# A change to a kernel

A Trainium2 kernel in Tile. Each change is traced through the code before it is run; then its result is given, and at the end why.

## The inputs

From the reference program:

~~~python
kernel_name = 'mk_conv_attn_hybrid_d2_conv_nchw128_f0d9c6'
~~~

The reference program's inputs, by name, type and shape:

~~~text
x: float32 [4, 128, 64, 64]
L0_conv_Wq: float32 [64, 128]
L0_conv_sq: float32 [64]
L0_conv_bq: float32 [64]
L0_conv_Wk: float32 [64, 128]
L0_conv_sk: float32 [64]
L0_conv_bk: float32 [64]
L0_conv_Wvg: float32 [256, 128]
L0_conv_svg: float32 [256]
L0_conv_bvg: float32 [256]
L0_conv_Wp: float32 [128, 128]
L0_conv_sp: float32 [128]
L0_conv_bp: float32 [128]
L1_attn_W: float32 [128, 128]
L1_attn_b: float32 [128]
L1_ffn_W: float32 [128, 128]
L1_ffn_V: float32 [128, 128]
L1_ffn_gamma: float32 [128]
L1_ffn_beta: float32 [128]
~~~

## The kernel

This version passes the check below.

~~~python
from collections import deque
from contextlib import ExitStack
import concourse.bass as bass
import concourse.tile as tile
from concourse import mybir
from concourse.masks import make_identity
from concourse._compat import with_exitstack
F32 = mybir.dt.float32
I32 = mybir.dt.int32
AF = mybir.ActivationFunctionType
ALU = mybir.AluOpType
AX = mybir.AxisListType
PSUM = bass.MemoryType.PSUM
DRAM = bass.MemoryType.DRAM
P = 128
B, C, N = 4, 128, 4096
DQ = 64
SCALE = DQ ** -0.5
GROUP = 4
NT = N // P
EPS_GN, EPS_LN, EPS_BN = 1e-5, 1e-5, 1e-5
QB = 512
NB = N // QB
NQ = QB // P
PAIRS = NT // 2
LAG = 2
SHIFT = 48.0
L, W = 32, 16
G = N // L
GB = QB // L
DEN_LO, DEN_HI = 2.0**-60, 2.0**100
TOL = 2.0**-18
SQ, BQ, SK, BK, SG, BG, GAMMA, BETA = range(8)
@with_exitstack
def conv_attn_hybrid_kernel(
    ctx: ExitStack,
    tc: tile.TileContext,
    x: bass.AP,
    wts: bass.AP,
    cols: bass.AP,
    rows: bass.AP,
    out: bass.AP,
):
    nc = tc.nc
    const = ctx.enter_context(tc.tile_pool(name="const", bufs=1))
    dram = ctx.enter_context(tc.tile_pool(name="dram", bufs=1, space=DRAM))
    t_d = dram.tile([B, NB, P, NQ, C], F32, name="t_d")
    t2_d = dram.tile([B, C, N], F32, name="t2_d")
    wx_d = dram.tile([B, C, N], F32, name="wx_d")
    w = const.tile([P, 8 * P], F32, name="w")
    nc.sync.dma_start(w, wts)
    w_q, w_k, w_v, w_g, w_p, w_a, w_f, v_t = (w[:, bass.ts(i, P)] for i in range(8))
    par = const.tile([P, 8], F32, name="par")
    nc.sync.dma_start(par, cols)
    bpc = const.tile([P, 1], F32, name="bpc")
    nc.sync.dma_start(bpc, rows[3:4, :].rearrange("a p -> p a"))
    bc = const.tile([P, 4, P], F32, name="bc")
    for i in range(4):
        nc.sync.dma_start(bc[:, i, :], rows[i, :].partition_broadcast(P))
    def col(i):
        return par[:, i : i + 1]
    ident = const.tile([P, P], F32, name="ident")
    make_identity(nc, ident)
    gavg = const.tile([P, P], F32, name="gavg")
    nc.gpsimd.memset(gavg, 1.0 / GROUP)
    gview = gavg.rearrange("p (g c) -> p g c", c=GROUP)
    nc.gpsimd.affine_select(
        out=gview, in_=gview, compare_op=ALU.is_ge, fill=0.0, base=0,
        pattern=[[-GROUP, P // GROUP], [0, GROUP]], channel_multiplier=1,
    )
    nc.gpsimd.affine_select(
        out=gview, in_=gview, compare_op=ALU.is_ge, fill=0.0, base=GROUP - 1,
        pattern=[[GROUP, P // GROUP], [0, GROUP]], channel_multiplier=-1,
    )
    mhalf = const.tile([P, NQ], F32, name="mhalf")
    nc.gpsimd.memset(mhalf, -0.5)
    ones = const.tile([P, 1], F32, name="ones")
    nc.gpsimd.memset(ones, 1.0)
    shift = const.tile([P, 1], F32, name="shift")
    nc.gpsimd.memset(shift, -SHIFT)
    w_vs = const.tile([P, P], F32, name="w_vs")
    nc.vector.tensor_mul(w_vs, w_v, bc[:, 0, :])
    w_ps = const.tile([P, P], F32, name="w_ps")
    nc.vector.tensor_mul(w_ps, w_p, bc[:, 2, :])
    def inv_sqrt(dst, var, eps):
        n = dst.shape[1]
        nc.gpsimd.tensor_scalar(dst, var, eps, None, ALU.add)
        nc.gpsimd.tensor_tensor(dst, dst, mhalf[:, :n], ALU.pow)
    par_ok = const.tile([P, 4], F32, name="par_ok")
    fast(
        tc, x, out, t_d, t2_d,
        dict(q=w_q, k=w_k, vs=w_vs, g=w_g, ps=w_ps, a=w_a, f=w_f, vt=v_t),
        col, par, bpc, bc, ident, gavg, ones, shift, inv_sqrt, par_ok,
    )
    with ExitStack() as st:
        ps = st.enter_context(tc.tile_pool(name="ps_f", bufs=1, space=PSUM))
        bad = const.tile([1, 1], I32, name="bad")
        n_ok = ps.tile([1, 1], F32, tag="f", name="n_ok")
        nc.tensor.matmul(n_ok, lhsT=par_ok[:, 0:1], rhs=ones, start=True, stop=True)
        nc.vector.tensor_scalar(bad, n_ok, P - 0.5, None, ALU.is_lt)
    again = nc.values_load(bad[0:1, 0:1], min_val=0, max_val=1, skip_runtime_bounds_check_because="a comparison gives 0 or 1")
    with tc.If(again > 0):
        general(
            tc, x, out, t2_d, wx_d,
            (w_q, w_k, w_vs, w_g, w_ps, w_a, w_f, v_t),
            col, par, bc, ident, gavg, inv_sqrt,
        )
def fast(
    tc, x, out, t_d, t2_d, wt, col, par, bpc, bc, ident, gavg, ones, shift, inv_sqrt, par_ok
):
    nc = tc.nc
    keep_ctx = ExitStack()
    keep = keep_ctx.enter_context(tc.tile_pool(name="keep", bufs=1))
    wxs = keep.tile([P, L, B, G], F32, name="wxs")
    bn_st = keep.tile([P, B * NB, 6], F32, name="bn_st")
    den_all = keep.tile([P, 2 * B * NT], F32, name="den_all")
    with ExitStack() as st:
        big = st.enter_context(tc.tile_pool(name="big", bufs=1))
        ep = st.enter_context(tc.tile_pool(name="ep", bufs=5))
        accp = st.enter_context(tc.tile_pool(name="accp", bufs=1))
        work = st.enter_context(tc.tile_pool(name="work", bufs=1))
        stat = st.enter_context(tc.tile_pool(name="stat", bufs=4))
        ps_s = st.enter_context(tc.tile_pool(name="ps_s", bufs=3, space=PSUM))
        ps_o = st.enter_context(tc.tile_pool(name="ps_o", bufs=1, space=PSUM))
        ps_m = st.enter_context(tc.tile_pool(name="ps_m", bufs=1, space=PSUM))
        pending: deque = deque()
        def flush():
            while pending:
                pending.popleft()()
        def attention(score_mm, bias, scale, v, key_tile, finish):
            fifo: deque = deque()
            o = None
            def weigh():
                nonlocal o
                n, p, e, acc = fifo.popleft()
                if p == 0:
                    o = ps_o.tile([P, QB], F32, tag="o", name="o")
                for h in range(2):
                    nc.tensor.matmul(
                        o, lhsT=v[:, key_tile(p, h), :], rhs=e[:, h, :],
                        start=(p == 0 and h == 0), stop=(p == PAIRS - 1 and h == 1),
                    )
                if p == PAIRS - 1:
                    finish(n, o, acc)
            for n in range(NB):
                acc = first = None
                for p in range(PAIRS):
                    ps = ps_s.tile([P, 2, QB], F32, tag="s", name="ps")
                    for h in range(2):
                        lhsT, rhs = score_mm(n, p, h)
                        nc.tensor.matmul(ps[:, h, :], lhsT=lhsT, rhs=rhs, start=True, stop=True)
                    e = ep.tile([P, 2, QB], F32, tag="e", name="e")
                    if bias is None:
                        nc.scalar.activation(e, ps, AF.Exp, scale=scale)
                    else:
                        nc.scalar.activation(e, ps, AF.Exp, bias=bias, scale=scale)
                    if p == 0:
                        first = e
                    elif p == 1:
                        acc = accp.tile([P, 2, QB], F32, tag="acc", name="acc", bufs=2)
                        nc.vector.tensor_tensor(acc, first, e, ALU.add)
                    else:
                        nc.vector.tensor_tensor(acc, acc, e, ALU.add)
                    fifo.append((n, p, e, acc))
                    if len(fifo) > LAG:
                        weigh()
                    if p % 2 == 0 and pending:
                        pending.popleft()()
            while fifo:
                weigh()
        def denominators(acc, at, rinv):
            m = ps_m.tile([P, NQ], F32, tag="m", name="md")
            for j in range(NQ):
                for h in range(2):
                    nc.tensor.matmul(
                        m[:, j : j + 1], lhsT=acc[:, h, bass.ts(j, P)], rhs=ones,
                        start=(h == 0), stop=(h == 1),
                    )
            den = den_all[:, at : at + NQ]
            nc.vector.tensor_copy(den, m)
            nc.vector.reciprocal(rinv, den)
        def layernorm(src, dst):
            mv = stat.tile([P, NQ, 2], F32, tag="mv", name="mv")
            rstd = stat.tile([P, NQ], F32, tag="rstd", name="rstd")
            for j in range(NQ):
                s6 = stat.tile([P, 6], F32, tag="s6", name="s6")
                nc.vector.bn_stats(s6, src[:, j, :])
                nc.vector.bn_aggr(mv[:, j, :], s6)
            inv_sqrt(rstd, mv[:, :, 1], EPS_LN)
            for j in range(NQ):
                nc.vector.tensor_scalar(
                    dst[:, j, :], src[:, j, :], mv[:, j, 0:1], rstd[:, j : j + 1],
                    ALU.subtract, ALU.mult,
                )
        def group_norm(b):
            xg = big.tile([P, N], F32, tag="xg", name="xg")
            for i in range(4):
                nc.sync.dma_start(xg[:, bass.ts(i, N // 4)], x[b, :, bass.ts(i, N // 4)])
            mv = stat.tile([P, 2], F32, tag="gmv", name="gmv")
            dev = stat.tile([P, 3], F32, tag="gdev", name="gdev")
            s6 = stat.tile([P, 8, 6], F32, tag="gs6", name="gs6", bufs=1)
            for i in range(8):
                nc.vector.bn_stats(s6[:, i, :], xg[:, bass.ts(i, 512)])
            nc.vector.bn_aggr(mv, s6.rearrange("p a b -> p (a b)"))
            m = ps_m.tile([P, 1], F32, tag="m", name="gm")
            nc.tensor.matmul(m, lhsT=gavg, rhs=mv[:, 0:1], start=True, stop=True)
            nc.vector.tensor_copy(dev[:, 0:1], m)
            nc.vector.tensor_sub(dev[:, 1:2], mv[:, 0:1], dev[:, 0:1])
            nc.vector.scalar_tensor_tensor(
                dev[:, 1:2], dev[:, 1:2], dev[:, 1:2], mv[:, 1:2], ALU.mult, ALU.add
            )
            m = ps_m.tile([P, 1], F32, tag="m", name="gv")
            nc.tensor.matmul(m, lhsT=gavg, rhs=dev[:, 1:2], start=True, stop=True)
            nc.vector.tensor_copy(dev[:, 2:3], m)
            inv_sqrt(dev[:, 2:3], dev[:, 2:3], EPS_GN)
            for i in range(4):
                xs = xg[:, bass.ts(i, N // 4)]
                nc.vector.tensor_scalar(
                    xs, xs, dev[:, 0:1], dev[:, 2:3], ALU.subtract, ALU.mult
                )
            return xg
        def project(xg):
            q = big.tile([P, N], F32, tag="q", name="q")
            k = big.tile([P, N // 2], F32, tag="k", name="k")
            v = big.tile([P, NT, P], F32, tag="v", name="v")
            for ch in range(N // 512):
                cs = bass.ts(ch, 512)
                ps = ps_s.tile([P, 2, 512], F32, tag="s", name="pqk")
                nc.tensor.matmul(ps[:, 0, :], lhsT=wt["q"], rhs=xg[:, cs], start=True, stop=True)
                nc.tensor.matmul(ps[:, 1, :], lhsT=wt["k"], rhs=xg[:, cs], start=True, stop=True)
                nc.vector.tensor_scalar(
                    q[:, cs], ps[:, 0, :], col(SQ), col(BQ), ALU.mult, ALU.add
                )
                h = slice(0, DQ) if ch < 4 else slice(DQ, P)
                nc.vector.tensor_scalar(
                    k[h, bass.ts(ch % 4, 512)], ps[h, 1, :], par[h, SK : SK + 1],
                    par[h, BK : BK + 1], ALU.mult, ALU.add,
                )
                pv = ps_s.tile([P, 2, 512], F32, tag="s", name="pvg")
                for i in range(4):
                    nc.tensor.matmul(
                        pv[:, 0, bass.ts(i, P)], lhsT=xg[:, bass.ts(4 * ch + i, P)], rhs=wt["vs"],
                        start=True, stop=True,
                    )
                nc.tensor.matmul(pv[:, 1, :], lhsT=wt["g"], rhs=xg[:, cs], start=True, stop=True)
                vc = v[:, bass.ts(ch, 4), :]
                nc.vector.tensor_tensor(
                    vc, pv[:, 0, :].rearrange("p (i c) -> p i c", c=P),
                    bc[:, 1:2, :].to_broadcast([P, 4, P]), ALU.add,
                )
                nc.scalar.activation(vc, vc, AF.Sigmoid)
                nc.scalar.activation(
                    xg[:, cs], pv[:, 1, :], AF.Sigmoid, bias=col(BG), scale=col(SG)
                )
                if pending:
                    pending.popleft()()
            return q, k, v
        def layer0(b, gate, q, k, v):
            h = big.tile([P, NT, C], F32, tag="h", name="h")
            qt = big.tile([P, N], F32, tag="qt", name="qt")
            def score_mm(n, p, half):
                r = bass.ts(half, DQ)
                return k[r, bass.ts(p, P)], q[r, bass.ts(n, QB)]
            def key_tile(p, half):
                return p + half * PAIRS
            def finish(n, o, acc):
                cs, ts = bass.ts(n, QB), bass.ts(n, NQ)
                og = work.tile([P, QB], F32, tag="og", name="og")
                nc.vector.tensor_tensor(og, o, gate[:, cs], ALU.mult)
                rinv = stat.tile([P, NQ], F32, tag="rinv", name="rinv")
                xb = work.tile([P, QB], F32, tag="xb", name="xb", bufs=2)
                t = work.tile([P, NQ, C], F32, tag="t", name="t", bufs=2)
                ht = work.tile([P, QB], F32, tag="th", name="ht")
                nc.sync.dma_start(xb, x[b, :, cs])
                nc.gpsimd.tensor_scalar(xb, xb, bpc, None, ALU.add)
                def sums():
                    denominators(acc, b * NT + n * NQ, rinv)
                def residual():
                    m = ps_m.tile([P, NQ, P], F32, tag="m", name="mx")
                    for j in range(NQ):
                        nc.tensor.transpose(m[:, j, :], xb[:, bass.ts(j, P)], ident)
                    nc.scalar.copy(t, m)
                def tokens():
                    m = ps_m.tile([P, NQ, P], F32, tag="m", name="mt")
                    for j in range(NQ):
                        nc.tensor.matmul(
                            m[:, j, :], lhsT=og[:, bass.ts(j, P)], rhs=wt["ps"],
                            start=True, stop=True,
                        )
                    for j in range(NQ):
                        nc.vector.scalar_tensor_tensor(
                            t[:, j, :], m[:, j, :], rinv[:, j : j + 1], t[:, j, :],
                            ALU.mult, ALU.add,
                        )
                    nc.sync.dma_start(t_d[b, n], t)
                    layernorm(t, h[:, ts, :])
                def turn():
                    m = ps_m.tile([P, QB], F32, tag="m", name="mh")
                    for j in range(NQ):
                        nc.tensor.transpose(m[:, bass.ts(j, P)], h[:, n * NQ + j, :], ident)
                    nc.scalar.copy(ht, m)
                def queries():
                    m = ps_m.tile([P, QB], F32, tag="m", name="mq")
                    nc.tensor.matmul(m, lhsT=wt["a"], rhs=ht, start=True, stop=True)
                    nc.scalar.copy(qt[:, cs], m)
                pending.extend([sums, residual, tokens, turn, queries])
            attention(score_mm, None, SCALE, v, key_tile, finish)
            return h, qt
        def layer1(b, h, qt):
            def score_mm(n, p, half):
                return qt[:, bass.ts(2 * p + half, P)], qt[:, bass.ts(n, QB)]
            def key_tile(p, half):
                return 2 * p + half
            def finish(n, o, acc):
                cs = bass.ts(n, QB)
                og = work.tile([P, QB], F32, tag="og", name="oa")
                nc.vector.tensor_copy(og, o)
                rinv = stat.tile([P, NQ], F32, tag="rinv", name="rinv")
                t = work.tile([P, NQ, C], F32, tag="t", name="t1", bufs=2)
                h2 = work.tile([P, NQ, C], F32, tag="h2", name="h2")
                th = work.tile([P, QB], F32, tag="th", name="th")
                nc.sync.dma_start(t, t_d[b, n])
                def sums():
                    denominators(acc, (B + b) * NT + n * NQ, rinv)
                def tokens():
                    m = ps_m.tile([P, NQ, P], F32, tag="m", name="mt")
                    for j in range(NQ):
                        nc.tensor.transpose(m[:, j, :], og[:, bass.ts(j, P)], ident)
                    for j in range(NQ):
                        nc.vector.scalar_tensor_tensor(
                            t[:, j, :], m[:, j, :], rinv[:, j : j + 1], t[:, j, :],
                            ALU.mult, ALU.add,
                        )
                    layernorm(t, h2)
                def result():
                    m = ps_m.tile([P, QB], F32, tag="m", name="mr")
                    for j in range(NQ):
                        nc.tensor.transpose(m[:, bass.ts(j, P)], t[:, j, :], ident)
                    t2 = work.tile([P, QB], F32, tag="xb", name="t2", bufs=2)
                    nc.scalar.copy(t2, m)
                    nc.sync.dma_start(t2_d[b, :, cs], t2)
                def turn():
                    m = ps_m.tile([P, QB], F32, tag="m", name="mh")
                    for j in range(NQ):
                        nc.tensor.transpose(m[:, bass.ts(j, P)], h2[:, j, :], ident)
                    nc.scalar.copy(th, m)
                def inputs():
                    m = ps_m.tile([P, QB], F32, tag="m", name="mw")
                    nc.tensor.matmul(m, lhsT=wt["f"], rhs=th, start=True, stop=True)
                    nc.vector.bn_stats(bn_st[:, b * NB + n, :], m)
                    nc.vector.tensor_copy(
                        wxs[:, :, b, bass.ts(n, GB)], m.rearrange("p (g i) -> p i g", i=L)
                    )
                pending.extend([sums, tokens, result, turn, inputs])
            attention(score_mm, shift, 1.0, h, key_tile, finish)
        for b in range(B):
            xg = group_norm(b)
            q, k, v = project(xg)
            flush()
            h, qt = layer0(b, xg, q, k, v)
            flush()
            layer1(b, h, qt)
        flush()
        ok = stat.tile([P, 2, 2 * B * NT], F32, tag="ok", name="ok", bufs=1)
        nc.vector.tensor_scalar(ok[:, 0, :], den_all, DEN_LO, None, ALU.is_ge)
        nc.vector.tensor_scalar(ok[:, 1, :], den_all, DEN_HI, None, ALU.is_le)
        nc.vector.tensor_reduce(par_ok[:, 1:2], ok.rearrange("p a b -> p (a b)"), AX.X, ALU.min)
    with ExitStack() as st:
        scan = st.enter_context(tc.tile_pool(name="scan", bufs=1))
        ps_r = st.enter_context(tc.tile_pool(name="ps_r", bufs=3, space=PSUM))
        t2 = scan.tile([P, B, N], F32, name="t2s")
        for b in range(B):
            nc.sync.dma_start(t2[:, b, :], t2_d[b])
        y = scan.tile([P, L, B, G], F32, name="y")
        state = scan.tile([P, B, G + 1], F32, name="state")
        nc.gpsimd.memset(state[:, :, 0:1], 0.0)
        mv = scan.tile([P, 2], F32, name="bn_mv")
        nc.vector.bn_aggr(mv, bn_st.rearrange("p a b -> p (a b)"))
        gain = scan.tile([P, 1], F32, name="gain")
        inv_sqrt(gain, mv[:, 1:2], EPS_BN)
        nc.vector.tensor_mul(gain, gain, col(GAMMA))
        bias = scan.tile([P, 1], F32, name="bias")
        nc.vector.tensor_mul(bias, mv[:, 0:1], gain)
        nc.vector.tensor_sub(bias, col(BETA), bias)
        dgain = scan.tile([P, P], F32, name="dgain")
        nc.vector.tensor_scalar(dgain, ident, gain, None, ALU.mult)
        HB = B // 2
        prev = [None, None]
        def step(i, outs, befores, first):
            for s in range(2):
                bs = slice(s * HB, (s + 1) * HB)
                ps = ps_r.tile([P, HB, G], F32, tag=f"r{s}", name="ps_r")
                nc.tensor.matmul(
                    ps, lhsT=dgain, rhs=wxs[:, i, bs, :], start=True, stop=first,
                    skip_group_check=True,
                )
                if not first:
                    nc.tensor.matmul(
                        ps, lhsT=wt["vt"], rhs=befores(bs), start=False, stop=True,
                        skip_group_check=True,
                    )
                nc.scalar.activation(outs(bs), ps, AF.Sigmoid, bias=bias)
        for i in range(L - W, L):
            if i == L - 1:
                outs = lambda bs: state[:, bs, 1:]
            else:
                outs = lambda bs, i=i: y[:, i, bs, :]
            step(i, outs, lambda bs, i=i: y[:, i - 1, bs, :], i == L - W)
        for i in range(L):
            if i == 0:
                befores = lambda bs: state[:, bs, :G]
            else:
                befores = lambda bs, i=i: y[:, i - 1, bs, :]
            step(i, lambda bs, i=i: y[:, i, bs, :], befores, False)
            if i % 4 == 3:
                for b in range(B):
                    to = t2[:, b, :].rearrange("p (g i) -> p i g", i=L)[:, i - 3 : i + 1, :]
                    nc.vector.tensor_tensor(to, to, y[:, i - 3 : i + 1, b, :], ALU.add)
                    if i == L - 1:
                        nc.sync.dma_start(out[b], t2[:, b, :])
        gap = y[:, 0, :, : G - 1]
        nc.vector.tensor_sub(gap, state[:, :, 1:G], y[:, L - 1, :, : G - 1])
        nc.vector.tensor_mul(gap, gap, gap)
        nc.vector.tensor_scalar(gap, gap, TOL * TOL, None, ALU.is_le)
        nc.vector.tensor_reduce(par_ok[:, 2:3], gap, AX.XY, ALU.min)
        nc.vector.tensor_mul(par_ok[:, 0:1], par_ok[:, 1:2], par_ok[:, 2:3])
    keep_ctx.close()
def general(tc, x, out, t2_d, wx_d, weights, col, par, bc, ident, gavg, inv_sqrt):
    nc = tc.nc
    w_q, w_k, w_vs, w_g, w_ps, w_a, w_f, v_t = weights
    QB = 256
    NQ = QB // P
    NB = N // QB
    KC = 1024
    NC = N // KC
    CS = 256
    LS = 128
    ctx = ExitStack()
    keep = ctx.enter_context(tc.tile_pool(name="gkeep", bufs=1))
    bn_st = keep.tile([P, B * NB, 6], F32, name="gbn_st")
    with ExitStack() as st:
        big = st.enter_context(tc.tile_pool(name="g_big", bufs=1))
        pp = st.enter_context(tc.tile_pool(name="g_pp", bufs=14))
        ptp = st.enter_context(tc.tile_pool(name="g_ptp", bufs=3))
        work = st.enter_context(tc.tile_pool(name="g_work", bufs=2))
        stat = st.enter_context(tc.tile_pool(name="g_stat", bufs=8))
        ps_s = st.enter_context(tc.tile_pool(name="g_ps_s", bufs=2, space=PSUM))
        ps_t = st.enter_context(tc.tile_pool(name="g_ps_t", bufs=2, space=PSUM))
        ps_o = st.enter_context(tc.tile_pool(name="g_ps_o", bufs=1, space=PSUM))
        ps_m = st.enter_context(tc.tile_pool(name="g_ps_m", bufs=1, space=PSUM))
        pending: deque = deque()
        def pop():
            if pending:
                pending.popleft()()
        def flush():
            while pending:
                pop()
        def attention(score_mm, scale, v, key_tile, finish):
            def scores(n, s):
                mx = stat.tile([P, NC], F32, tag="mx", name="mx")
                ls = stat.tile([P, NC], F32, tag="ls", name="ls")
                chunks = []
                for c in range(NC):
                    ps = ps_s.tile([P, 2, 512], F32, tag="s", name="ps")
                    for half in range(2):
                        lhsT, rhs = score_mm(n * NQ + s, c, half)
                        nc.tensor.matmul(ps[:, half, :], lhsT=lhsT, rhs=rhs, start=True, stop=True)
                    p = pp.tile([P, KC], F32, tag="p", name="p")
                    nc.vector.tensor_scalar(
                        p, ps.rearrange("p a b -> p (a b)"), scale, None, ALU.mult, ALU.max,
                        accum_out=mx[:, c : c + 1],
                    )
                    chunks.append(p)
                    pop()
                nmax = stat.tile([P, 1], F32, tag="nmax", name="nmax")
                nc.vector.tensor_reduce(nmax, mx, AX.X, ALU.max, negate=True)
                for c in range(NC):
                    nc.scalar.activation(
                        chunks[c], chunks[c], AF.Exp, bias=nmax, accum_out=ls[:, c : c + 1]
                    )
                rinv = stat.tile([P, 1], F32, tag="rinv", name="rinv")
                nc.vector.tensor_reduce(rinv, ls, AX.X, ALU.add)
                nc.vector.reciprocal(rinv, rinv)
                return chunks, rinv
            def weigh(o, probs, s, alone):
                pairs = [(c, j) for c in (2 * s, 2 * s + 1) for j in range(0, KC // P, 2)]
                ready: deque = deque()
                def products():
                    c, j, pt = ready.popleft()
                    for i in range(2):
                        nc.tensor.matmul(
                            o, lhsT=v[:, key_tile(c, j + i), :], rhs=pt[:, i, :],
                            start=(c == 0 and j + i == 0),
                            stop=(c == NC - 1 and j + i == KC // P - 1),
                        )
                for m, (c, j) in enumerate(pairs):
                    tp = ps_t.tile([P, 2, QB], F32, tag="t", name="tp")
                    for i in range(2):
                        for q in range(NQ):
                            nc.tensor.transpose(
                                tp[:, i, bass.ts(q, P)], probs[q][c][:, bass.ts(j + i, P)], ident
                            )
                    pt = ptp.tile([P, 2, QB], F32, tag="pt", name="pt")
                    if m % 2:
                        nc.scalar.copy(pt, tp)
                    else:
                        nc.vector.tensor_copy(pt, tp)
                    ready.append((c, j, pt))
                    if len(ready) > 1:
                        products()
                    if alone and m % 3 == 2:
                        pop()
                while ready:
                    products()
            before = None
            for n in range(NB + 1):
                now = []
                for s in range(NQ):
                    if n < NB:
                        now.append(scores(n, s))
                    if before is not None:
                        if s == 0:
                            o = ps_o.tile([P, QB], F32, tag="o", name="o")
                        weigh(o, [b[0] for b in before], s, n == NB)
                if before is not None:
                    finish(n - 1, o, [b[1] for b in before])
                before = now
        def layernorm(src, dst):
            mv = stat.tile([P, NQ, 2], F32, tag="mv", name="mv")
            rstd = stat.tile([P, NQ], F32, tag="rstd", name="rstd")
            for j in range(NQ):
                s6 = stat.tile([P, 6], F32, tag="s6", name="s6")
                nc.vector.bn_stats(s6, src[:, j, :])
                nc.vector.bn_aggr(mv[:, j, :], s6)
            inv_sqrt(rstd, mv[:, :, 1], EPS_LN)
            for j in range(NQ):
                nc.vector.tensor_scalar(
                    dst[:, j, :], src[:, j, :], mv[:, j, 0:1], rstd[:, j : j + 1],
                    ALU.subtract, ALU.mult,
                )
        def group_norm(b):
            xb = big.tile([P, N], F32, tag="x", name="xb")
            for i in range(2):
                nc.sync.dma_start(xb[:, bass.ts(i, N // 2)], x[b, :, bass.ts(i, N // 2)])
            xg = big.tile([P, N], F32, tag="xg", name="xg")
            mv = stat.tile([P, 2], F32, tag="gmv", name="gmv")
            dev = stat.tile([P, 3], F32, tag="gdev", name="gdev")
            def stats():
                s6 = stat.tile([P, 8, 6], F32, tag="gs6", name="gs6", bufs=1)
                for i in range(8):
                    nc.vector.bn_stats(s6[:, i, :], xb[:, bass.ts(i, 512)])
                nc.vector.bn_aggr(mv, s6.rearrange("p a b -> p (a b)"))
            def mean():
                m = ps_m.tile([P, 1], F32, tag="m", name="gm")
                nc.tensor.matmul(m, lhsT=gavg, rhs=mv[:, 0:1], start=True, stop=True)
                nc.vector.tensor_copy(dev[:, 0:1], m)
                nc.vector.tensor_sub(dev[:, 1:2], mv[:, 0:1], dev[:, 0:1])
                nc.vector.scalar_tensor_tensor(
                    dev[:, 1:2], dev[:, 1:2], dev[:, 1:2], mv[:, 1:2], ALU.mult, ALU.add
                )
            def normalise():
                m = ps_m.tile([P, 1], F32, tag="m", name="gv")
                nc.tensor.matmul(m, lhsT=gavg, rhs=dev[:, 1:2], start=True, stop=True)
                nc.vector.tensor_copy(dev[:, 2:3], m)
                inv_sqrt(dev[:, 2:3], dev[:, 2:3], EPS_GN)
                nc.vector.tensor_scalar(
                    xg, xb, dev[:, 0:1], dev[:, 2:3], ALU.subtract, ALU.mult
                )
            return xb, xg, [stats, mean, normalise]
        def project(xg):
            q = big.tile([P, N], F32, tag="q", name="q")
            k = big.tile([P, N // 2], F32, tag="k", name="k")
            v = big.tile([P, NT, P], F32, tag="v", name="v")
            for ch in range(N // 512):
                cs = bass.ts(ch, 512)
                ps = ps_s.tile([P, 2, 512], F32, tag="s", name="pqk")
                nc.tensor.matmul(ps[:, 0, :], lhsT=w_q, rhs=xg[:, cs], start=True, stop=True)
                nc.tensor.matmul(ps[:, 1, :], lhsT=w_k, rhs=xg[:, cs], start=True, stop=True)
                nc.vector.tensor_scalar(
                    q[:, cs], ps[:, 0, :], col(SQ), col(BQ), ALU.mult, ALU.add
                )
                h = slice(0, DQ) if ch < 4 else slice(DQ, P)
                nc.vector.tensor_scalar(
                    k[h, bass.ts(ch % 4, 512)], ps[h, 1, :], par[h, SK : SK + 1],
                    par[h, BK : BK + 1], ALU.mult, ALU.add,
                )
                pv = ps_s.tile([P, 2, 512], F32, tag="s", name="pvg")
                for i in range(4):
                    nc.tensor.matmul(
                        pv[:, 0, bass.ts(i, P)], lhsT=xg[:, bass.ts(4 * ch + i, P)], rhs=w_vs,
                        start=True, stop=True,
                    )
                nc.tensor.matmul(pv[:, 1, :], lhsT=w_g, rhs=xg[:, cs], start=True, stop=True)
                vc = v[:, bass.ts(ch, 4), :]
                nc.vector.tensor_tensor(
                    vc, pv[:, 0, :].rearrange("p (i c) -> p i c", c=P),
                    bc[:, 1:2, :].to_broadcast([P, 4, P]), ALU.add,
                )
                nc.scalar.activation(vc, vc, AF.Sigmoid)
                nc.scalar.activation(
                    xg[:, cs], pv[:, 1, :], AF.Sigmoid, bias=col(BG), scale=col(SG)
                )
                pop()
            return q, k, v
        def layer0(xb, gate, q, k, v):
            t = big.tile([P, NT, C], F32, tag="t", name="t")
            h = big.tile([P, NT, C], F32, tag="h", name="h")
            qt = big.tile([P, N], F32, tag="qt", name="qt")
            def score_mm(i, c, half):
                r = bass.ts(half, DQ)
                return q[r, bass.ts(i, P)], k[r, bass.ts(c, 512)]
            def key_tile(c, j):
                return (c + 4 * (j // 4)) * 4 + j % 4
            def finish(n, o, rinv):
                cs, ts = bass.ts(n, QB), bass.ts(n, NQ)
                og = work.tile([P, QB], F32, tag="og", name="og")
                nc.vector.tensor_tensor(og, o, gate[:, cs], ALU.mult)
                def tokens():
                    m = ps_m.tile([P, 2 * NQ, P], F32, tag="m", name="mt")
                    for j in range(NQ):
                        nc.tensor.transpose(m[:, j, :], xb[:, bass.ts(n * NQ + j, P)], ident)
                    for j in range(NQ):
                        nc.tensor.matmul(
                            m[:, NQ + j, :], lhsT=og[:, bass.ts(j, P)], rhs=w_ps,
                            start=True, stop=True,
                        )
                    nc.vector.tensor_tensor(
                        t[:, ts, :], m[:, :NQ, :], bc[:, 3:4, :].to_broadcast([P, NQ, P]), ALU.add
                    )
                    for j in range(NQ):
                        tj = t[:, n * NQ + j, :]
                        nc.vector.scalar_tensor_tensor(
                            tj, m[:, NQ + j, :], rinv[j], tj, ALU.mult, ALU.add
                        )
                    layernorm(t[:, ts, :], h[:, ts, :])
                ht = work.tile([P, QB], F32, tag="ht", name="ht")
                def turn():
                    m = ps_m.tile([P, QB], F32, tag="m", name="mh")
                    for j in range(NQ):
                        nc.tensor.transpose(m[:, bass.ts(j, P)], h[:, n * NQ + j, :], ident)
                    nc.scalar.copy(ht, m)
                def queries():
                    m = ps_m.tile([P, QB], F32, tag="m", name="mq")
                    nc.tensor.matmul(m, lhsT=w_a, rhs=ht, start=True, stop=True)
                    nc.vector.tensor_copy(qt[:, cs], m)
                pending.extend([tokens, turn, queries])
            attention(score_mm, SCALE, v, key_tile, finish)
            return t, h, qt
        def layer1(b, t, h, qt):
            def score_mm(i, c, half):
                return qt[:, bass.ts(i, P)], qt[:, bass.ts(2 * c + half, 512)]
            def key_tile(c, j):
                return c * (KC // P) + j
            def finish(n, o, rinv):
                cs, ts = bass.ts(n, QB), bass.ts(n, NQ)
                og = work.tile([P, QB], F32, tag="og", name="oa")
                nc.vector.tensor_copy(og, o)
                h2 = work.tile([P, NQ, C], F32, tag="h2", name="h2")
                th = work.tile([P, 2, QB], F32, tag="th", name="th")
                def tokens():
                    m = ps_m.tile([P, NQ, P], F32, tag="m", name="mt")
                    for j in range(NQ):
                        nc.tensor.transpose(m[:, j, :], og[:, bass.ts(j, P)], ident)
                    for j in range(NQ):
                        tj = t[:, n * NQ + j, :]
                        nc.vector.scalar_tensor_tensor(
                            tj, m[:, j, :], rinv[j], tj, ALU.mult, ALU.add
                        )
                    layernorm(t[:, ts, :], h2)
                def turn():
                    m = ps_m.tile([P, 2, QB], F32, tag="m", name="mh")
                    for j in range(NQ):
                        nc.tensor.transpose(m[:, 0, bass.ts(j, P)], t[:, n * NQ + j, :], ident)
                        nc.tensor.transpose(m[:, 1, bass.ts(j, P)], h2[:, j, :], ident)
                    nc.scalar.copy(th, m)
                    nc.sync.dma_start(t2_d[b, :, cs], th[:, 0, :])
                def inputs():
                    m = ps_m.tile([P, QB], F32, tag="m", name="mw")
                    nc.tensor.matmul(m, lhsT=w_f, rhs=th[:, 1, :], start=True, stop=True)
                    wx = work.tile([P, QB], F32, tag="wx", name="wx")
                    nc.vector.tensor_copy(wx, m)
                    nc.vector.bn_stats(bn_st[:, b * NB + n, :], wx)
                    nc.sync.dma_start(wx_d[b, :, cs], wx)
                pending.extend([tokens, turn, inputs])
            attention(score_mm, 1.0, h, key_tile, finish)
        xb, xg, steps = group_norm(0)
        pending.extend(steps)
        flush()
        for b in range(B):
            q, k, v = project(xg)
            flush()
            t, h, qt = layer0(xb, xg, q, k, v)
            if b + 1 < B:
                xb, xg, steps = group_norm(b + 1)
                pending.extend(steps)
            layer1(b, t, h, qt)
        flush()
    scan = ctx.enter_context(tc.tile_pool(name="g_scan", bufs=2))
    ps_r = ctx.enter_context(tc.tile_pool(name="g_ps_r", bufs=2, space=PSUM))
    mv = keep.tile([P, 2], F32, name="gbn_mv")
    nc.vector.bn_aggr(mv, bn_st.rearrange("p a b -> p (a b)"))
    gain = keep.tile([P, 1], F32, name="ggain")
    inv_sqrt(gain, mv[:, 1:2], EPS_BN)
    nc.vector.tensor_mul(gain, gain, col(GAMMA))
    last = None
    for ck in range(N // CS):
        cs = bass.ts(ck, CS)
        wx = scan.tile([P, B, CS], F32, tag="wx", name="wxc")
        nc.sync.dma_start(wx, wx_d[:, :, cs].rearrange("b h n -> h b n"))
        t2 = scan.tile([P, B, CS], F32, tag="t2", name="t2c")
        nc.sync.dma_start(t2, t2_d[:, :, cs].rearrange("b h n -> h b n"))
        wn = scan.tile([P, CS, B], F32, tag="wn", name="wn")
        nc.vector.tensor_scalar(
            wn.rearrange("p n b -> p b n"), wx, mv[:, 0:1], gain, ALU.subtract, ALU.mult
        )
        nc.vector.tensor_scalar(wn, wn, col(BETA), None, ALU.add)
        y = scan.tile([P, CS, B], F32, tag="y", name="y")
        for part in range(CS // LS):
            ps = ps_r.tile([P, LS, B], F32, tag="r", name="ps_r")
            nc.tensor.matmul(
                ps, lhsT=ident, rhs=wn[:, bass.ts(part, LS), :], start=True, stop=False,
                skip_group_check=True,
            )
            for i in range(LS):
                if last is not None:
                    nc.tensor.matmul(
                        ps[:, i, :], lhsT=v_t, rhs=last, start=False, stop=(i == LS - 1),
                        skip_group_check=True,
                    )
                last = y[:, part * LS + i, :]
                nc.scalar.activation(last, ps[:, i, :], AF.Sigmoid)
        nc.vector.tensor_tensor(t2, t2, y.rearrange("p n b -> p b n"), ALU.add)
        nc.sync.dma_start(out[:, :, cs].rearrange("b h n -> h b n"), t2)
    ctx.close()
def kernel(**inputs):
    import numpy as _np
    import concourse.bacc as _bacc
    import concourse.tile as _tile
    from concourse import mybir as _mybir
    from concourse.bass_utils import run_bass_kernel_spmd as _run
    g = {k: _np.asarray(v) for k, v in inputs.items()}
    c0 = {k[len("L0_conv_"):]: v for k, v in g.items() if k.startswith("L0_conv_")}
    mid = c0["Wvg"].shape[0] // 2
    wts = _np.concatenate(
        [
            c0["Wq"].T, c0["Wq"].T, c0["Wk"].T, c0["Wk"].T,
            c0["Wvg"].T, c0["Wp"].T, g["L1_attn_W"], g["L1_ffn_W"].T, g["L1_ffn_V"].T,
        ],
        axis=1,
    )
    cols = _np.stack(
        [
            _np.concatenate([c0["sq"], c0["sq"]]), _np.concatenate([c0["bq"], c0["bq"]]),
            _np.concatenate([c0["sk"], c0["sk"]]), _np.concatenate([c0["bk"], c0["bk"]]),
            c0["svg"][mid:], c0["bvg"][mid:], g["L1_ffn_gamma"], g["L1_ffn_beta"],
        ],
        axis=1,
    )
    rows = _np.stack([c0["svg"][:mid], c0["bvg"][:mid], c0["sp"], c0["bp"]])
    shape = g["x"].shape
    given = {"x": g["x"].reshape(B, C, N), "wts": wts, "cols": cols, "rows": rows}
    nc = _bacc.Bacc("TRN2", target_bir_lowering=False, num_devices=1)
    arrays, args = {}, []
    for name, a in given.items():
        a = _np.ascontiguousarray(a)
        arrays[f"in_{name}_dram"] = a
        args.append(nc.dram_tensor(f"in_{name}_dram", a.shape, _mybir.dt.from_np(a.dtype), kind="ExternalInput").ap())
    args.append(nc.dram_tensor("out_0_dram", (B, C, N), F32, kind="ExternalOutput").ap())
    with _tile.TileContext(nc) as tc:
        conv_attn_hybrid_kernel(tc, *args)
    r = _run(nc, [arrays], core_ids=[0])
    return r.results[0]["out_0_dram"].reshape(shape)
~~~

## The check

Each version is built for the chip and then run in the instruction-level simulator with its race detector on. The run must end, and the outputs must be finite and agree with the reference within bounds. A version can fail by a data race, a semaphore race, a deadlock, NaN or inf, wrong values, a read of memory that it has not written, or a refusal by the build. The simulator fills memory that was never written with NaN and refuses most reads of bytes that still belong to an earlier tile. Tile gives a tile its slot at its first write; tiles of one tag take their slots in the order in which the code first writes them, while other ready work may be reordered; a deadlock over slots is found when the kernel is built. The race detector takes semaphore waits and drains, with what follows from them, as order. Queue order serves between TensorE's matmuls and transposes, except in the row-tile case below; on another engine it does not order a compute instruction's write after an earlier compute instruction's read, whatever the distance. It also counts as data races, when nothing orders them, two engines on one PSUM bank and 32-partition quadrant, reads included; two matmuls from different row tiles of one tiling mode into one bank and quadrant; and two Pool instructions in which different Q7 cores both read or both write the same 16 partitions, the cores being counted from each operand's start partition. A wait on an engine's compute instruction covers its earlier compute instructions. Most reads of SBUF or PSUM bytes last written under another tensor's name are refused, padding included.

## Change 1, to the kernel above

~~~diff
--- before.py
+++ after.py
@@ -120,8 +120,8 @@
         accp = st.enter_context(tc.tile_pool(name="accp", bufs=1))
         work = st.enter_context(tc.tile_pool(name="work", bufs=1))
         stat = st.enter_context(tc.tile_pool(name="stat", bufs=4))
-        ps_s = st.enter_context(tc.tile_pool(name="ps_s", bufs=3, space=PSUM))
-        ps_o = st.enter_context(tc.tile_pool(name="ps_o", bufs=1, space=PSUM))
+        ps_s = st.enter_context(tc.tile_pool(name="ps_s", bufs=2, space=PSUM))
+        ps_o = st.enter_context(tc.tile_pool(name="ps_o", bufs=3, space=PSUM))
         ps_m = st.enter_context(tc.tile_pool(name="ps_m", bufs=1, space=PSUM))
         pending: deque = deque()
         def flush():
@@ -307,22 +307,67 @@
             attention(score_mm, None, SCALE, v, key_tile, finish)
             return h, qt
         def layer1(b, h, qt):
-            def score_mm(n, p, half):
-                return qt[:, bass.ts(2 * p + half, P)], qt[:, bass.ts(n, QB)]
-            def key_tile(p, half):
-                return 2 * p + half
-            def finish(n, o, acc):
+            oacc = big.tile([P, NB, QB], F32, tag="q", name="oacc")
+            dd = [big.tile([P, 2, NQ, NQ, NQ, 32], F32, tag="v", name="dd")]
+            tt = [big.tile([P, 2, NQ, NQ, NQ, 32], F32, tag="xg", name="tt"),
+                  big.tile([P, 1, NQ, NQ, NQ, 32], F32, tag="k", name="tt1")]
+            slots = accp.tile([P, NT, NB], F32, tag="acc", name="slots", bufs=2)
+            fifo: deque = deque()
+            turned: deque = deque()
+            clock = 0
+            n_turned = 0
+            def direct():
+                n, a, i, e, o = fifo.popleft()
+                for half in range(2):
+                    nc.tensor.matmul(
+                        o, lhsT=h[:, NQ * a + 2 * i + half, :], rhs=e[:, half, :],
+                        start=(a == n and i == 0 and half == 0),
+                        stop=(a == 0 and i == 1 and half == 1),
+                    )
+                if a == 0 and i == 1:
+                    close(n, o)
+            def reversed_products():
+                _, n, a, t = turned.popleft()
+                ot = ps_o.tile([P, QB], F32, tag="o", name="ot")
+                for j in range(NQ):
+                    nc.tensor.matmul(
+                        ot, lhsT=h[:, NQ * n + j, :],
+                        rhs=t[:, :, j, :, :].rearrange("q p k j -> q k p j"),
+                        start=(j == 0), stop=(j == NQ - 1),
+                    )
+                nc.vector.tensor_reduce(
+                    slots[:, bass.ts(n, NQ), a], t.rearrange("q p b k j -> q b p (k j)"),
+                    AX.XY, ALU.add,
+                )
+                if n == NB - 1:
+                    nc.vector.tensor_copy(oacc[:, a, :], ot)
+                else:
+                    nc.vector.tensor_tensor(oacc[:, a, :], oacc[:, a, :], ot, ALU.add)
+                if a == 0:
+                    finish(n)
+            ogs = {}
+            def close(n, o):
+                og = work.tile([P, QB], F32, tag="og", name="oa")
+                if n == NB - 1:
+                    nc.vector.tensor_copy(og, o)
+                else:
+                    nc.vector.tensor_tensor(og, o, oacc[:, n, :], ALU.add)
+                ogs[n] = og
+                if n == 0:
+                    finish(n)
+            def finish(n):
                 cs = bass.ts(n, QB)
-                og = work.tile([P, QB], F32, tag="og", name="oa")
-                nc.vector.tensor_copy(og, o)
+                og = ogs.pop(n)
                 rinv = stat.tile([P, NQ], F32, tag="rinv", name="rinv")
                 t = work.tile([P, NQ, C], F32, tag="t", name="t1", bufs=2)
                 h2 = work.tile([P, NQ, C], F32, tag="h2", name="h2")
                 th = work.tile([P, QB], F32, tag="th", name="th")
                 nc.sync.dma_start(t, t_d[b, n])
-                def sums():
-                    denominators(acc, (B + b) * NT + n * NQ, rinv)
                 def tokens():
+                    at = (B + b) * NT + n * NQ
+                    den = den_all[:, at : at + NQ]
+                    nc.vector.tensor_reduce(den, slots[:, bass.ts(n, NQ), :], AX.X, ALU.add)
+                    nc.vector.reciprocal(rinv, den)
                     m = ps_m.tile([P, NQ, P], F32, tag="m", name="mt")
                     for j in range(NQ):
                         nc.tensor.transpose(m[:, j, :], og[:, bass.ts(j, P)], ident)
@@ -351,8 +396,58 @@
                     nc.vector.tensor_copy(
                         wxs[:, :, b, bass.ts(n, GB)], m.rearrange("p (g i) -> p i g", i=L)
                     )
-                pending.extend([sums, tokens, result, turn, inputs])
-            attention(score_mm, shift, 1.0, h, key_tile, finish)
+                pending.extend([tokens, result, turn, inputs])
+            for n in range(NB - 1, -1, -1):
+                o = None
+                for a in range(n, -1, -1):
+                    if a < n:
+                        d = dd[0][:, n_turned % 2]
+                        k3 = n_turned % 3
+                        t = tt[0][:, k3] if k3 < 2 else tt[1][:, 0]
+                        n_turned += 1
+                    for i in range(2):
+                        ps = ps_s.tile([P, 2, QB], F32, tag="s", name="ps")
+                        e = ep.tile([P, 2, QB], F32, tag="e", name="e")
+                        for half in range(2):
+                            at = NQ * a + 2 * i + half
+                            nc.tensor.matmul(
+                                ps[:, half, :], lhsT=qt[:, bass.ts(at, P)],
+                                rhs=qt[:, bass.ts(n, QB)], start=True, stop=True,
+                            )
+                        for half in range(2):
+                            at = NQ * a + 2 * i + half
+                            nc.scalar.activation(
+                                e[:, half, :], ps[:, half, :], AF.Exp, bias=shift,
+                                accum_out=slots[:, at, n : n + 1],
+                            )
+                            if a < n:
+                                nc.vector.transpose(
+                                    d.rearrange("q f b k j -> q k b f j")[:, 2 * i + half],
+                                    e[:, half, :].rearrange("q (b f j) -> q b f j", b=NQ, f=NQ),
+                                )
+                        if o is None:
+                            o = ps_o.tile([P, QB], F32, tag="o", name="o")
+                        fifo.append((n, a, i, e, o))
+                        clock += 1
+                        if len(fifo) > LAG:
+                            direct()
+                            if a == n and i == 0:
+                                direct()
+                        if turned and turned[0][0] <= clock:
+                            reversed_products()
+                        elif pending:
+                            pending.popleft()()
+                    if a < n:
+                        for p in range(NQ):
+                            for f in range(NQ):
+                                nc.sync.dma_start(
+                                    t[bass.ts(f, 32), p], d[bass.ts(p, 32), f]
+                                )
+                        turned.append((clock + 4, n, a, t))
+            while fifo:
+                direct()
+            while turned:
+                reversed_products()
         for b in range(B):
             xg = group_norm(b)
             q, k, v = project(xg)
~~~

### Trace

1. Hunks in order.
- Pools: `ps_s` bufs 3→2, `ps_o` bufs 1→3.
- `layer1` head: `score_mm` and `key_tile` go. New tiles are `oacc` (tag q), `dd` (tag v), `tt` (tag xg), `tt1` (tag k) and `slots` (tag acc, bufs 2). New closures are `direct`, `reversed_products` and `close`; `finish(n)` takes `ogs.pop(n)`; `tokens` builds `den` from `slots`.
- `layer1` tail: the `attention` call becomes a triangular loop over (n, a ≤ n), with `accum_out`, `nc.vector.transpose` into `d`, and 16 SBUF-to-SBUF DMAs into `t`.

2. Space. PSUM: ps_s 2×2 banks, ps_o 3, ps_m 1, total 8 of 8. SBUF per partition, against each tag's old size: `oacc` 8×512×4 = 16 KiB (q 16), `dd` 2×64×32×4 = 16 KiB (v 16), `tt` 16 KiB (xg 16), `tt1` 8 KiB (k 8), `slots` 1 KiB (acc 4). No tag grows.

3. Is the `og` slot (work, bufs 1) a deadlock? `close(n)` writes `og(n)`, which needs `og(n+1)` released by `tokens(n+1)`. `clock` counts trips; n=7 runs clock 1..16.
- `fifo` pops: at clock 1, `len(fifo)` is 1, so nothing runs. From clock 3, one `direct` runs per trip, with lag 2. At the end of n=7, entries 15 and 16 remain.
- Clock 17 (a==n, i==0): append gives length 3, and two `direct` calls pop 15 and 16. `close(7)` runs at 17. At clock 18 the length is 2 and nothing pops. At 19, entry 17 pops. The pattern repeats per block: `close(n)` falls on the first trip of n−1.
- `turned` for (7,a): a=6 is appended at clock 4 and due at 8; a=0 is appended at 16 and due at 20. So `finish(7)` runs at 20, after `close(7)` at 17, and `ogs.pop(7)` finds its entry.
- n=6 runs clock 17..30. (6,5) is appended at 20 and due at 24, then 26, 28, 30, 32, with (6,0) at 34. Pending pops at 21, 22, 23 and 25 drain all four closures. `close(6)` at 31 follows `tokens(7)` at 21.

4. Later blocks, as start, close and finish clocks.
- n=5 runs 31..42; n=4 43..52; n=3 53..60; n=2 61..66; n=1 67..70; n=0 71..72. In total 72 = 2×36 trips.
- (n,a) is due at end-of-a clock + 4, always even, so odd trips always serve `pending`.
- `finish(6)` 34, `tokens(6)` 35, `close(5)` 43. `finish(3)` 64, `tokens(3)` 65, `close(2)` 67. (2,1) is due at 68 and (2,0) at 70.
- `finish(2)` runs at 70. At clock 71 (a==n==0, i==0), the two `direct` calls come before the `elif pending` line, so `close(1)` writes `og(1)` before `tokens(2)` is traced.
- What is pending then? The closures of n=3 pop at 65 (tokens), 67 (result) and 69 (turn). Clock 66 has (3,0) done at 64 and (2,1) appended at 64 and due at 68, so 66 is also free. The pops are therefore 65, 66, 67 and 69, and the queue is empty before `finish(2)` at 70.
- At 71 the order is `og(1)` write, then `tokens(2)`, which reads `og(2)`.

5. Two live `og` tiles in one slot: is there a cycle? Tile gives the slot at first write and may reorder other ready work. The write of `og(1)` waits for the release of `og(2)`, whose readers are the transposes in `tokens(2)`.
- These need `og(2)` (written at 67) and an `m` slot, freed by `inputs(3)`. Neither depends on `og(1)`, so the scheduler can place them first.
- After the loop, `while fifo` runs `close(0)`, which writes `og(0)` and calls `finish(0)`. `og(0)` needs the release of `og(1)`, read by `tokens(1)`. (1,0) is appended at 70 and due at 74, so it runs only in `while turned`, after `finish(0)`.
- `pending` therefore holds the rest of n=2, then `tokens(0)`, `result(0)`, `turn(0)`, `inputs(0)`, then `tokens(1)` and the others.

6. Follow tag `m` (ps_m, bufs 1). The code first writes `mt` of `tokens(0)`, by `nc.tensor.transpose(m[:, j, :], og[...], ident)` reading `og(0)`. `mt` of `tokens(1)` is written later in code.
- Tiles of one tag are first written in code order, so `mt(1)` comes after `mt(0)`.
- `mt(0)` needs `og(0)` written. `og(0)` needs the single slot, held by `og(1)` since `close(1)`. `og(1)` is released only after the transposes into `mt(1)`.
- The cycle is `og(0)` → release `og(1)` → first write `mt(1)` → first write `mt(0)` → `og(0)`. Writing `og(0)` ahead of `og(1)` is barred by the same tag-order rule. No line breaks this cycle; it is a slot deadlock at build.

7. `ps_o` slots. At clock 18, `o(6)` is not yet written (first `direct` at 19) and `ot(7,1)` is written after `o(7)` closes at 17. At most one `o` and rotating `ot` tiles are live, within 3 bufs. Each `ot` has its own bank with `start=(j == 0)`; `o` starts at (a==n, i==0, half 0) and stops at a==0.

8. `d`/`t` rotation. `t` index k3 is read at end clock + 4. Its next DMA write is three turns later, at least 6 clocks on, and is traced after the read. `d` is rewritten two turns later, after its DMAs are traced. Tile orders these pairs.

9. `slots` coverage. `accum_out` fills `slots[:, at, n]` for key tile block a ≤ n. The reduce fills `slots[:, ts(n), a]` for a < n. For token block n, columns n' ≥ n come from activations of earlier-or-same blocks and columns a < n come from the reduces, the last at a==0 just before `finish(n)`. All 8 columns are written before `tokens(n)`. `oacc[:, n]` is last added by (n+1,n). For n=0, (1,0) runs after `close(0)`, so `og(0)` reads `oacc[:, 0, :]` without block 1's term, and `oacc` is finite but incomplete. For n=1, (2,1) runs at 68, before `close(1)` at 71. For n=2, (3,2) is due at 60, before 67. So token block 0 would give wrong values if the kernel ran.

10. Operand legality. The `(k j)` grouping in `t.rearrange` joins adjacent dims. The matmul `rhs` has three free dims, 4×4×32 = 512. The Trainium skill page "VectorE: DVE Perf Modes" states that the DVE transpose works on 32×32 blocks, which matches j = 32. The DMAs take partitions from dim 0 only. Whether the builder accepts a multi-dim output for `nc.vector.transpose` is not shown in the printed lines.

11. Weighing. The slot cycle of step 6 between `og` and `m` holds on every schedule and is found at build, so it is met first. The missing (1,0) term in `og(0)` would give wrong values only in a run. A refusal of the transpose operands is possible but not shown. The forecast is a deadlock.

Verdict before the run: it deadlocks (chance of passing: 3 in 100).

### Result

The version deadlocked.

~~~text
DeadlockException: Deadlock detected!
Tile oa_3482 (needed by I-3483, InstTensorTensor from kernel.py::354) is waiting for a slot of tag 'og' of pool 'work' (bufs=1); all of that tag's slots are held by oa_3431.
Tile q_3532 (needed by I-3538, InstTensorScalarPtr from kernel.py::231) is waiting for a slot of tag 'q' (without tag= or offset=, a tile's tag is its name) of pool 'big' (bufs=1); all of that tag's slots are held by oacc_1816.
Tile pvg_3560 (needed by I-3561, InstMatmult from kernel.py::241) is waiting for a slot of tag 's' of pool 'ps_s' (bufs=2); all of that tag's slots are held by pqk_3535, pqk_3555.
If the tiles on a line above must be live at the same time, raise bufs= for their tag or give some of them another tag.
  line 864, in kernel: with _tile.TileContext(nc) as tc:
~~~

## Trying a fix

Steps 5, 6 and 9 found this: oa_3482 is og(0), written at line 354 by close(0), and oa_3431 is og(1). The blocked q_3532 and pvg_3560 follow, since close(0) still reads oacc_1816. Product (1,0) and the readers of og(1) must precede close(0).

~~~diff
--- before.py
+++ after.py
@@ -445,8 +445,9 @@
                                 )
                         turned.append((clock + 4, n, a, t))
+            while turned:
+                reversed_products()
+            flush()
             while fifo:
                 direct()
-            while turned:
-                reversed_products()
         for b in range(B):
             xg = group_norm(b)
~~~

close(1) has run at clock 71, so finish(1) finds ogs[1]. The flush traces tokens(1) before og(0), so mt(1) precedes mt(0) and the single og slot is freed. oacc[:, 0, :] now holds the (1,0) term before close(0) reads it. No space is added. What remains is what the deadlock hid: a race among the SBUF DMAs, the transposes and the accumulated sums, or a wrong transpose layout. Chance of passing: 80 in 100.

The patched version passed the check.

The pass confirms that the reordered drain cures the fault, and the result agrees with the reference; it was not run on a chip. The try says that the readers of `og(1)` "must precede close(0)". That is too strong: `close(1)` precedes `tokens(2)` in the code. The slots need only `tokens(1)` traced before `tokens(0)`, while the product (1,0) does have to precede `close(0)`. The added `flush()`, which no run tested alone, may order more than needed, and gives up interleaving those closures with the next batch's code.

## Why change 1 failed

The deciding rule is Tile's: tiles of one tag are first written in code order. With `bufs=1` for `og`, the block order of the `og` writes has to match that of the `mt` writes, however many slots `m` has. In the kernel before the change, one `attention` loop called `finish` in block order, and each `tokens` was traced before the next `og` write.

The second fault, in step 9, has its own rule: a read takes what the code wrote before it. No ordering of instructions could bring a term into `oacc[:, 0, :]` that the code adds after `close(0)` reads it. No run showed this fault alone, because the build stopped first.

On a chip. The build stops while the instructions are being ordered, so no program exists and nothing reaches a chip.

The trace in hindsight. Step 6 decided it, using the queue order found in step 5; the clock counts hold on recount, apart from the first list of pops in step 4.

Step 4 first says the closures pop at "65 (tokens), 67 (result) and 69 (turn)". The true pops are 65 (tokens), 66 (result), 67 (turn) and 69 (inputs), and the same step corrects the clocks.

Step 10 left open whether the builder accepts the operands of `nc.vector.transpose`. The patched version keeps them and passes, so the build accepts them.

Step 5's claim that `og(1)` gets its slot despite being traced before `tokens(2)` fits the message, and the patched version keeps that order.

To carry over. When a change splits a tile's write from its deferred readers across two queues, run the final drain loops by hand. Check for each tag that the readers which free a slot do not wait, through data or through the first-write order of another tag, for the tile that needs that slot. With `bufs=1` and each tile's readers making the first write of a tile of one other tag, as here, the readers have to be traced in the same block order as the writers. Check also that every term of a sum is added before the code reads the sum.
